# A change to a kernel

A Trainium2 kernel in Tile for eight cores. Each change is traced through the code before it is run; then its result is given, and at the end why.

## The inputs

From the reference program:

~~~python
kernel_name = 'mk_adj_preln_d4_adj_r2_61312c'
~~~

The reference program's inputs, by name, type and shape, before any split over the cores:

~~~text
x: bfloat16 [8, 1024, 256]
adj: bfloat16 [8, 1024, 1024]
nodemask: bfloat16 [8, 1024]
L0_gnn_Wqk: bfloat16 [256, 512]
L0_gnn_Wv: bfloat16 [256, 256]
L1_gnn_Wq: bfloat16 [256, 256]
L1_gnn_bq: bfloat16 [256]
L1_gnn_Wk: bfloat16 [256, 256]
L1_gnn_bk: bfloat16 [256]
L1_gnn_Wv: bfloat16 [256, 256]
L1_gnn_bv: bfloat16 [256]
L1_gnn_Wo: bfloat16 [256, 256]
L1_gnn_bo: bfloat16 [256]
L2_gnn_W1: bfloat16 [512, 256]
L2_gnn_b1: bfloat16 [512]
L2_gnn_gamma: bfloat16 [512]
L2_gnn_beta: bfloat16 [512]
L2_gnn_W2: bfloat16 [256, 512]
L2_gnn_b2: bfloat16 [256]
L3_gnn_Wq_w: bfloat16 [256, 256]
L3_gnn_Wq_b: bfloat16 [256]
L3_gnn_Wk_w: bfloat16 [256, 256]
L3_gnn_Wk_b: bfloat16 [256]
L3_gnn_Wv_w: bfloat16 [256, 256]
L3_gnn_Wv_b: bfloat16 [256]
~~~

## The kernel

This version passes the check below.

~~~python
from concourse import bass, mybir
from concourse.masks import make_identity
from concourse.replica_groups import get_cc_xor_peer_info
BF = mybir.dt.bfloat16
F32 = mybir.dt.float32
ALU = mybir.AluOpType
ACT = mybir.ActivationFunctionType
AX = mybir.AxisListType
ET = mybir.EngineType
N = 1024
D = 256
P = 128
T = N // P
H = 8
HD = D // H
L1_SCALE = 2.0 * HD ** -0.5
NEG = -3.0e38
EPS = 1e-5
LAG = 8
def input_shard_spec():
    b = ("core_a", "core_b", "hbm")
    return {"x": (b, None, None), "adj": (b, None, None), "nodemask": (b, None)}
def kernel(tc, ins, outs):
    nc = tc.nc
    with (
        tc.sbuf_pool(name="const", bufs=1) as cp,
        tc.sbuf_pool(name="work", bufs=3) as wp,
        tc.sbuf_pool(name="att", bufs=4) as ap_,
        tc.psum_pool(name="psS", bufs=2) as psS,
        tc.psum_pool(name="psB", bufs=4) as psB,
        tc.manual_schedule(engines={ET.PE, ET.Activation, ET.DVE, ET.Pool, ET.SP}),
    ):
        build(tc, nc, ins, outs[0], cp, wp, ap_, psS, psB)
PIECES = tuple((t, 1) for t in range(T))
def build(tc, nc, ins, out, cp, wp, ap_, psS, psB):
    x_in, adj_in, mask_in = ins["x"], ins["adj"], ins["nodemask"]
    V, S, G_, PE, SP = nc.vector, nc.scalar, nc.gpsimd, nc.tensor, nc.sync
    def ps_small(shape, dtype=F32):
        return psB.tile(shape, dtype, name="b")
    S.preload_act_table_set("natural_log_exp_and_others")
    xb = cp.tile([P, T, D], BF, name="xb", tag="t_xb_qT")
    xpm = cp.tile([P, T, D], BF, name="xpm", tag="t_xpm_h2")
    adjT = cp.tile([P, T, N], BF, name="adjT")
    adj = cp.tile([P, T, N], BF, name="adj", tag="t_adj_ev")
    wqkT = cp.tile([P, 4, D], BF, name="wqkT", tag="t_wqk_W1")
    w0 = cp.tile([P, 2, 2 * D], BF, name="w0", tag="t_w0_W2")
    adj_rows = adj_in[0].rearrange("(p t) k -> t p k", t=T)
    xb_src = x_in[0].rearrange("(t p) d -> p t d", p=P)
    SP.dma_start(out=xb[:, 0:4, :], in_=xb_src[:, 0:4, :])
    S.dma_start(out=xb[:, 4:8, :], in_=xb_src[:, 4:8, :])
    mrow = cp.tile([T, P], BF, name="mrow")
    S.dma_start(out=mrow[:], in_=mask_in[0].rearrange("(r p) -> r p", p=P))
    S.dma_start(out=w0[:], in_=ins["L0_gnn_Wqk"][:, :].rearrange("(a p) o -> p a o", p=P))
    for t in range(T):
        SP.dma_start_transpose(out=adjT[:, :, t * P:(t + 1) * P], in_=adj_rows[t])
    SP.dma_start(out=xpm[:], in_=x_in[0].rearrange("(p t) d -> p t d", t=T))
    def wT(name, rows, cols, tag=None):
        t = cp.tile([P, cols // P, rows], BF, name=name + "T", tag=tag or name + "T")
        SP.dma_start_transpose(out=t[:], in_=ins[name][:, :])
        return t
    WkT = wT("L1_gnn_Wk", D, D)
    WqT = wT("L1_gnn_Wq", D, D)
    adj_pm = adj_in[0].rearrange("(p t) k -> p t k", t=T)
    SP.dma_start(out=adj[:, 0:2, :], in_=adj_pm[:, 0:2, :])
    WvT = wT("L1_gnn_Wv", D, D)
    SP.dma_start(out=adj[:, 2:8, :], in_=adj_pm[:, 2:8, :])
    WoT = wT("L1_gnn_Wo", D, D)
    V3T = wT("L3_gnn_Wv_w", D, D)
    epsc = cp.tile([P, 1], F32, name="epsc")
    G_.memset(epsc[:], EPS)
    neghalf = cp.tile([P, 1], F32, name="neghalf")
    G_.memset(neghalf[:], -0.5)
    ident = cp.tile([P, P], BF, name="ident")
    make_identity(nc, ident[:])
    mpm = cp.tile([P, T], BF, name="mpm")
    G_.dma_start(out=mpm[:], in_=mask_in[0].rearrange("(p t) -> p t", t=T))
    vec = cp.tile([22, P], BF, name="vec")
    r = 0
    for v, n in [
        (ins["L1_gnn_bq"], 2), (ins["L1_gnn_bk"], 2), (ins["L1_gnn_bv"], 2),
        (ins["L2_gnn_b1"], 4), (ins["L2_gnn_gamma"], 4), (ins["L2_gnn_beta"], 4),
        (ins["L3_gnn_Wq_b"], 2), (ins["L3_gnn_Wk_b"], 2),
    ]:
        src = v[0, :] if len(v.shape) == 2 else v[:]
        G_.dma_start(out=vec[r:r + n, :], in_=src.rearrange("(r p) -> r p", p=P))
        r += n
    mpmf = cp.tile([P, T], F32, name="mpmf")
    G_.tensor_copy(mpmf[:], mpm[:])
    identf = cp.tile([P, P], F32, name="identf")
    make_identity(nc, identf[:])
    ones_mat = cp.tile([P, P], F32, name="ones_mat")
    G_.memset(ones_mat[:], 1.0)
    mean_mat = cp.tile([P, P], BF, name="mean_mat")
    G_.memset(mean_mat[:], 1.0 / 512)
    hmask = cp.tile([P, 4], F32, name="hmask")
    G_.memset(hmask[:], 0.0)
    for j in range(4):
        G_.memset(hmask[32 * j:32 * j + 32, j:j + 1], 1.0)
    def bc_load(name):
        t = cp.tile([P, D], BF, name=name + "_bc")
        G_.dma_start(out=t[:], in_=ins[name][:].partition_broadcast(P))
        return t
    Wq3 = cp.tile([P, 2, D], BF, name="Wq3")
    Wk3 = cp.tile([P, 2, D], BF, name="Wk3")
    NQ = 4
    qTz = cp.tile([P, 4, 2, NQ * P], BF, name="qTz")
    def rstd(dst, var, scale=1.0):
        S.activation(dst, var, ACT.Ln, bias=epsc[:], scale=scale)
        S.activation(dst, dst, ACT.Exp, scale=-0.5)
    def tr_pair(xn, hT, t, slots, eng="s"):
        ps = ps_small([P, 2, 2 * P], BF)
        for k in range(2):
            for a in range(2):
                PE.transpose(ps[:, a, k * P:(k + 1) * P], xn[:, t + k, a * P:(a + 1) * P], ident[:])
        if not slots:
            if eng == "v":
                V.tensor_scalar_max(hT[:, :, t * P:(t + 2) * P], ps[:], 0.0)
            else:
                S.activation(hT[:, :, t * P:(t + 2) * P], ps[:], ACT.Relu)
            return
        for a in range(2):
            o = hT[:, a, :].rearrange("p (q t) -> p t q", t=T)[:, t:t + 2, :]
            i = ps[:, a, :].rearrange("p (t q) -> p t q", t=2)
            if eng == "v":
                V.tensor_copy(o, i)
            else:
                S.copy(o, i)
    def tr_slot(xn, hT, t, n, eng):
        ps = ps_small([P, 2, n * P], BF)
        for k in range(n):
            for a in range(2):
                PE.transpose(ps[:, a, k * P:(k + 1) * P], xn[:, t + k, a * P:(a + 1) * P], ident[:])
        (V.tensor_copy if eng == "v" else S.copy)(hT[:, :, t * P:(t + n) * P], ps[:])
    def tr_pair_split(xn, hT, t):
        for a in range(2):
            ps = ps_small([P, 2, P], BF)
            for k in range(2):
                PE.transpose(ps[:, k, :], xn[:, t + k, a * P:(a + 1) * P], ident[:])
            o = hT[:, a, :].rearrange("p (q t) -> p t q", t=T)[:, t:t + 2, :]
            (V.tensor_copy if a else S.copy)(o, ps[:])
    def warm(n):
        ps = psS.tile([P, N], F32, name="s")
        for _ in range(n):
            PE.matmul(ps[:, 0:512], ident[:], xb[:, 0:2, :], start=True, stop=True)
    def stats_all(ts, src, mv):
        prev = None
        for t in ts:
            st = wp.tile([P, 6], F32, name="bnst", bufs=6)
            V.bn_stats(st[:], src(t))
            if prev is not None:
                V.bn_aggr(mv[:, prev[0], :], prev[1][:])
            prev = (t, st)
        V.bn_aggr(mv[:, prev[0], :], prev[1][:])
    def neg_mean(eng, nm, mv, rs, ts):
        if eng is V:
            V.scalar_tensor_tensor(nm[:, ts], mv[:, ts, 0], -1.0, rs[:, ts], ALU.mult, ALU.mult)
            return
        for t in range(ts.start, ts.stop):
            eng.tensor_scalar(nm[:, t:t + 1], mv[:, t, 0:1], rs[:, t:t + 1], -1.0, ALU.mult, ALU.mult)
    def relu_ln(dst, src, rs, nm, t):
        S.activation(dst, src, ACT.Relu, bias=nm[:, t:t + 1], scale=rs[:, t:t + 1])
    mv0 = cp.tile([P, T, 2], F32, name="mv0")
    rs0 = cp.tile([P, T], F32, name="rs0")
    xn0 = cp.tile([P, T, D], BF, name="xn0", tag="t_xn")
    hm = cp.tile([P, T, D], BF, name="hm", tag="t_hm_z2")
    h0T = cp.tile([P, 2, N], BF, name="h0T", tag="t_hT")
    nm0 = cp.tile([P, T], F32, name="nm0")
    maskT = cp.tile([P, T], F32, name="maskT")
    def hm0(eng, t):
        eng.tensor_scalar(hm[:, t, :], xn0[:, t, :], 0.0, maskT[:, t:t + 1], ALU.max, ALU.mult)
    def agg_mm(ps, t, js, first, last):
        for j in js:
            PE.matmul(
                ps, adjT[:, j, t * P:(t + 1) * P], hm[:, j, :], start=first and j == js[0], stop=last and j == js[-1]
            )
    def xn_v(t):
        V.tensor_scalar(
            xn0[:, t, :], xb[:, t, :], mv0[:, t, 0:1], rs0[:, t:t + 1], ALU.subtract, ALU.mult
        )
    xbt = lambda t: xb[:, t, :]
    stats_all(range(0, 4), xbt, mv0)
    rstd(rs0[:, 0:4], mv0[:, 0:4, 1])
    mps = ps_small([P, T], BF)
    PE.transpose(mps[:], mrow[:], ident[0:T, 0:T])
    wps = [ps_small([P, 2, D], BF) for _ in range(2)]
    for b in range(4):
        for a in range(2):
            PE.transpose(wps[b // 2][:, b % 2, a * P:(a + 1) * P], w0[:, a, b * P:(b + 1) * P], ident[:])
    stats_all(range(4, 6), xbt, mv0)
    neg_mean(V, nm0, mv0, rs0, slice(0, 4))
    V.tensor_copy(maskT[:], mps[:])
    stats_all(range(6, 8), xbt, mv0)
    for b in range(2):
        V.tensor_copy(wqkT[:, 2 * b:2 * b + 2, :], wps[b][:])
    relu_ln(xn0[:, 0, :], xb[:, 0, :], rs0, nm0, 0)
    relu_ln(xn0[:, 1, :], xb[:, 1, :], rs0, nm0, 1)
    rstd(rs0[:, 4:8], mv0[:, 4:8, 1])
    relu_ln(xn0[:, 2, :], xb[:, 2, :], rs0, nm0, 2)
    relu_ln(xn0[:, 3, :], xb[:, 3, :], rs0, nm0, 3)
    hm0(V, 0)
    hm0(V, 1)
    xn_v(4)
    xn_v(5)
    hm0(V, 4)
    hm0(V, 5)
    xn_v(6)
    hm0(V, 2)
    xn_v(7)
    hm0(V, 6)
    hm0(V, 7)
    hm0(V, 3)
    G_.memset(qTz[:], 0.0)
    G_.dma_start(out=w0[:, :, D:2 * D], in_=ins["L0_gnn_Wv"][:, :].rearrange("(a p) o -> p a o", p=P))
    bo_bc, b2_bc, bv3_bc = bc_load("L1_gnn_bo"), bc_load("L2_gnn_b2"), bc_load("L3_gnn_Wv_b")
    for w, n in ((Wq3, "L3_gnn_Wq_w"), (Wk3, "L3_gnn_Wk_w")):
        G_.dma_start(out=w[:], in_=ins[n][:, :].rearrange("(a p) d -> p a d", p=P))
    HT = cp.tile([P, T, N], BF, name="HT", tag="t_HT_wt3")
    HB = cp.tile([P, T, N], BF, name="HB", tag="t_HB_rr")
    x = cp.tile([P, T, D], F32, name="x")
    wl = cp.tile([P, T], F32, name="wl")
    be = cp.tile([P, T], F32, name="be")
    h0T_s = h0T[:].rearrange("p a (q t) -> p a t q", t=T)
    qts = {}
    warm(3)
    agg0 = psS.tile([P, N], F32, name="s")[:, 0:D]
    tr_pair(xn0, h0T, 0, False)
    agg_mm(agg0, 0, (0, 1), True, False)
    tr_pair(xn0, h0T, 2, False)
    agg_mm(agg0, 0, (4, 5), False, False)
    for a in range(2):
        ps = ps_small([P, D])
        for tb in range(2):
            PE.matmul(
                ps[:], wqkT[:, tb, a * P:(a + 1) * P], wqkT[:, 2 + tb, :], start=tb == 0, stop=tb == 1
            )
        S.copy(w0[:, a, 0:D], ps[:])
    tr_pair(xn0, h0T, 4, False)
    agg_mm(agg0, 0, (2, 6, 7, 3), False, True)
    tr_pair(xn0, h0T, 6, False, "v")
    def q_mm(t):
        ps = ps_small([P, D])
        for a in range(2):
            PE.matmul(ps[:], h0T_s[:, a, t, :], w0[:, a, 0:D], start=a == 0, stop=a == 1)
        qts[t] = wp.tile([P, D], F32, name="qt", tag="qt", bufs=3)
        S.activation(qts[t][:], ps[:], ACT.Copy, scale=mpmf[:, t:t + 1])
    v0 = {}
    def hb(eng, *es):
        for e in es:
            if eng is S:
                S.activation(HB[:, e, :], HT[:, e, :], ACT.Copy, scale=be[:, e:e + 1])
            else:
                eng.tensor_scalar(HB[:, e, :], HT[:, e, :], be[:, e:e + 1], 1.0, ALU.mult, ALU.mult)
    def v_mm(*ts):
        for t in ts:
            if t % 4 == 0:
                v0[t // 4] = psS.tile([P, 4, D], F32, name="s")
            for a in range(2):
                PE.matmul(v0[t // 4][:, t % 4, :], h0T_s[:, a, t, :], w0[:, a, D:2 * D], start=a == 0, stop=a == 1)
    def ht(*es):
        for e in es:
            V.tensor_scalar(
                HT[:, e, :], adjT[:, e, :], 0.0, 0.0, ALU.not_equal, ALU.add, accum_out=be[:, e:e + 1]
            )
    def be_inv(e):
        V.tensor_scalar_max(be[:, e:e + 4], be[:, e:e + 4], 1.0)
        V.reciprocal(be[:, e:e + 4], be[:, e:e + 4])
    agg1 = ps_small([P, D])[:]
    agg_mm(agg1, 1, tuple(range(T)), True, True)
    for t in range(3):
        q_mm(t)
    for t in range(T):
        ps = agg0
        if t == 1:
            ps = agg1
        elif t:
            ps = ps_small([P, D])[:] if t % 2 else psS.tile([P, N], F32, name="s")[:, 0:D]
            agg_mm(ps, t, tuple(range(T)), True, True)
        if t == 2:
            vps = ps_small([P, 22], BF)
            PE.transpose(vps[:], vec[:], ident[0:22, 0:22])
            vT = cp.tile([P, 22], F32, name="vT")
            S.copy(vT[:], vps[:])
        if 2 <= t < T - 1:
            q_mm(t + 1)
        if t == 4:
            hb(S, 2)
        junk = wp.tile([P, D], BF, name="junk", bufs=2)
        V.tensor_tensor_reduce(
            out=junk[:], in0=ps, in1=qts[t][:], scale=1.0 / 16, scalar=0.0,
            op0=ALU.mult, op1=ALU.add, accum_out=wl[:, t:t + 1],
        )
        if t == 1:
            ht(0, 1)
        if t == 2:
            ht(2, 3)
            be_inv(0)
            hb(G_, 0, 1, 3)
        if t in (3, 4):
            ht(2 * t - 2)
            ht(2 * t - 1)
    bqT, bkT, bvT = vT[:, 0:2], vT[:, 2:4], vT[:, 4:6]
    b1T, gamT, betT = vT[:, 6:10], vT[:, 10:14], vT[:, 14:18]
    b3qT = vT[:, 18:20]
    b3b = cp.tile([P, 2], BF, name="b3b")
    G_.tensor_copy(b3b[:], b3qT)
    wmx = cp.tile([P, 1], F32, name="wmx")
    V.reduce_max(wmx[:], wl[:], axis=AX.X)
    be_inv(4)
    hb(V, 7)
    hb(S, 6)
    hb(G_, 4, 5)
    v_mm(0, 1, 2, 3)
    psm = ps_small([P, P])
    PE.matmul(psm[:], wmx[:].to_broadcast([P, P]), identf[:], start=True, stop=True)
    v_mm(4, 5, 6, 7)
    ngm = cp.tile([P, 1], F32, name="ngm")
    V.tensor_reduce(ngm[:], psm[:], axis=AX.X, op=ALU.max, negate=True)
    we = cp.tile([P, T], F32, name="we")
    wes = cp.tile([P, 1], F32, name="wes")
    S.activation(we[:], wl[:], ACT.Exp, bias=ngm[:], scale=1.0, accum_out=wes[:])
    psz = ps_small([P, 1])
    PE.matmul(psz[:], ones_mat[:], wes[:], start=True, stop=True)
    sm = cp.tile([P, T], F32, name="sm")
    rz0 = cp.tile([P, 1], F32, name="rz0")
    V.reciprocal(rz0[:], psz[:])
    V.tensor_scalar_mul(sm[:], we[:], rz0[:])
    Gm = cp.tile([P, T, N], BF, name="Gm")
    left = [N - m * P for m in range(T)]
    def g_bank(*parts, ps=None):
        ps = ps_small([P, 512]) if ps is None else ps
        o = 0
        for n, (m, c0, w) in enumerate(parts):
            for e in range(T):
                PE.matmul(
                    ps[:, o:o + w], HT[:, e, m * P:(m + 1) * P], HB[:, e, c0:c0 + w], start=e == 0, stop=e == T - 1
                )
                if e < T - 1 or n < len(parts) - 1:
                    yield w / 2048
            o += w
        o = 0
        for m, c0, w in parts:
            S.copy(Gm[:, m, c0:c0 + w], ps[:, o:o + w])
            o += w
            left[m] -= w
            if left[m] == 0 and m < T - 1:
                SP.dma_start_transpose(out=Gm[:, m + 1:T, m * P:(m + 1) * P], in_=Gm[:, m, (m + 1) * P:N])
        yield w / 2048
    hn1 = cp.tile([P, T, D], BF, name="hn1", tag="t_xn")
    h1T = cp.tile([P, 2, N], BF, name="h1T", tag="t_hT")
    mv1 = cp.tile([P, T, 2], F32, name="mv1")
    rs1 = cp.tile([P, T], F32, name="rs1")
    nm1 = cp.tile([P, T], F32, name="nm1")
    kT = cp.tile([P, 2, N], BF, name="kT", tag="t_kT")
    qT = cp.tile([P, 2, N], BF, name="qT", tag="t_xb_qT")
    def nat(dst, m, half):
        return dst[:, m, :].rearrange("p (q t) -> p t q", t=T)[:, 4 * half:4 * half + 4, :]
    def proj(W, hT, m, half):
        ps = ps_small([P, 512])
        for a in range(2):
            PE.matmul(
                ps[:].rearrange("p (t q) -> p t q", t=4), W[:, a, m * P:(m + 1) * P], nat(hT, a, half),
                start=a == 0, stop=a == 1,
            )
        return ps
    def k_proj(W, bias, dst, hT, m, half, eng):
        ps = proj(W, hT, m, half)[:].rearrange("p (t q) -> p t q", t=4)
        if eng == "v":
            V.tensor_scalar_add(nat(dst, m, half), ps, bias[:, m:m + 1])
        else:
            S.activation(nat(dst, m, half), ps, ACT.Identity, bias=bias[:, m:m + 1])
    def q_proj(W, bias, dst, hT, m, half, eng):
        ps = proj(W, hT, m, half)
        o = dst[:, m, half * 512:(half + 1) * 512]
        if eng == "v":
            V.tensor_scalar_add(o, ps[:], bias[:, m:m + 1])
        else:
            S.activation(o, ps[:], ACT.Identity, bias=bias[:, m:m + 1])
    def q_strips(j, t, n):
        js = slice(32 * j, 32 * j + 32)
        b = (t % NQ) * P
        G_.dma_start(out=qTz[js, j, :, b:b + n * P], in_=qT[js, :, t * P:(t + n) * P])
    def q_mask(h):
        G_.tensor_scalar(
            qTz[:, h % 4, h // 4, 0:P], qT[:, h // 4, 0:P], hmask[:, h % 4:h % 4 + 1], 1.0, ALU.mult, ALU.mult
        )
    sts = {}
    def s_mm(u):
        t, h = u // H, u % H
        sts[u] = psS.tile([P, N], F32, name="s")
        for half in range(2):
            hs = slice(half * 512, (half + 1) * 512)
            PE.matmul(sts[u][:, hs], qTz[:, h % 4, h // 4, (t % NQ) * P:(t % NQ + 1) * P], kT[:, h // 4, hs], start=True, stop=True)
    bst = {}
    def ln1_add(*ts):
        for k in ts:
            V.scalar_tensor_tensor(
                x[:, k, :], v0[k // 4][:, k % 4, :], sm[:, k:k + 1], xpm[:, k, :], ALU.mult, ALU.add
            )
    def ln1_add_pool(k):
        S.activation(x[:, k, :], v0[k // 4][:, k % 4, :], ACT.Copy, scale=sm[:, k:k + 1])
        G_.tensor_add(x[:, k, :], x[:, k, :], xpm[:, k, :])
    def ln1_hv(*ks):
        for k in ks:
            V.tensor_scalar(hn1[:, k, :], x[:, k, :], mv1[:, k, 0:1], rs1[:, k:k + 1], ALU.subtract, ALU.mult)
        for k in ks:
            V.tensor_scalar_max(hn1[:, k, :], hn1[:, k, :], 0.0)
    def ln1_bn(t):
        for k in (t, t + 1):
            bst[k] = wp.tile([P, 6], F32, name="bnst", bufs=6)
            V.bn_stats(bst[k][:], x[:, k, :])
    def ln1_ag(t):
        for k in (t, t + 1):
            V.bn_aggr(mv1[:, k, :], bst[k][:])
        rstd(rs1[:, t:t + 2], mv1[:, t:t + 2, 1])
    def ln1_h(t):
        neg_mean(G_, nm1, mv1, rs1, slice(t, t + 2))
        for k in (t, t + 1):
            relu_ln(hn1[:, k, :], x[:, k, :], rs1, nm1, k)
    dnc = cp.tile([P, T], F32, name="dnc")
    dnr = cp.tile([P, N], F32, name="dnr")
    dn_ps = []
    def dn_part(t):
        if t == 0:
            dn_ps.append(ps_small([P, T]))
        for e in range(T):
            PE.matmul(
                dn_ps[0][:, t:t + 1], HT[:, e, t * P:(t + 1) * P], adjT[:, e, 0:1], start=e == 0, stop=e == T - 1
            )
    dnw = cp.tile([P, 2, T], F32, name="dnw")
    def dn_col():
        V.tensor_single_scalar(dnw[:, 1, :], dnw[:, 0, :], 0.0, ALU.is_gt)
        V.tensor_scalar_max(dnc[:], dnw[:, 0, :], 1e-37)
        V.reciprocal(dnc[:], dnc[:])
        G_.tensor_mul(dnc[:], dnc[:], dnw[:, 1, :])
    def dn_row(half):
        ps = ps_small([P, 512])
        for k in range(4):
            t = half * 4 + k
            PE.matmul(
                ps[:, k * P:(k + 1) * P], dnc[:, t:t + 1].to_broadcast([P, P]), identf[:], start=True, stop=True
            )
            if k == 3:
                S.copy(dnr[:, half * 512:(half + 1) * 512], ps[:])
            yield 0.26
    M3 = cp.tile([P, 2, D], BF, name="M3")
    b3T = cp.tile([P, 2], F32, name="b3T")
    c1 = cp.tile([P, D], F32, name="c1")
    bvb = cp.tile([P, 2, P], BF, name="bvb")
    G_.tensor_copy(bvb[:], bvT.unsqueeze(2).to_broadcast([P, 2, P]))
    def fold_mm(ps):
        for m in range(2):
            for o in range(2):
                PE.matmul(
                    ps[:, 512 + m * D:512 + (m + 1) * D], Wq3[:, o, m * P:(m + 1) * P], Wk3[:, o, :],
                    start=o == 0, stop=o == 1,
                )
        for a in range(2):
            PE.matmul(ps[:, 0:D], bvb[:, a, :], WoT[:, a, :], start=a == 0, stop=a == 1)
        for m in range(2):
            for o in range(2):
                PE.matmul(
                    ps[:, D + m:D + m + 1], Wk3[:, o, m * P:(m + 1) * P], b3b[:, o:o + 1], start=o == 0, stop=o == 1
                )
    def fold_copy(ps):
        S.copy(c1[:], ps[:, 0:D])
        S.copy(b3T[:], ps[:, D:D + 2])
        S.copy(M3[:], ps[:, 512:1024].rearrange("p (m d) -> p m d", m=2))
    def c1_jobs():
        pool_jobs.append(lambda: G_.tensor_add(c1[:], c1[:], bo_bc[:]))
        for t in range(T):
            pool_jobs.append(lambda t=t: G_.tensor_add(x[:, t, :], x[:, t, :], c1[:]))
    def q_late(m):
        q_proj(WqT, bqT, qT, h1T, m, 1, "s")
        yield 0.5
    for t in range(4, T):
        ln1_add_pool(t)
    g0 = g_bank((0, 0, 512))
    for _ in g0:
        pass
    for t in range(T):
        dn_part(t)
    ln1_add(0, 1)
    ln1_bn(0)
    ln1_add(2)
    ln1_ag(0)
    ln1_add(3)
    ln1_bn(2)
    ln1_h(0)
    ln1_ag(2)
    ln1_bn(4)
    S.copy(dnw[:, 0, :], dn_ps[0][:])
    neg_mean(G_, nm1, mv1, rs1, slice(2, 4))
    ln1_ag(4)
    relu_ln(hn1[:, 2, :], x[:, 2, :], rs1, nm1, 2)
    ln1_bn(6)
    v1 = cp.tile([P, T, H, HD + 1], BF, name="v1", tag="t_v")
    G_.memset(v1[:, :, :, HD:HD + 1], 1.0)
    W2c = cp.tile([P, 4, D + 1], BF, name="W2c")
    gb = cp.tile([P, 2, 4, P], BF, name="gb", tag="t_hm_z2")
    gamb, betb = gb[:, 0], gb[:, 1]
    G_.tensor_copy(betb, betT.unsqueeze(2).to_broadcast([P, 4, P]))
    G_.tensor_scalar_mul(gamb, gamT.unsqueeze(2).to_broadcast([P, 4, P]), 1.0 / 512)
    G_.memset(W2c[:, :, D:D + 1], 1.0 / 512)
    def v_proj(kt2, eng):
        ps = ps_small([P, 2, D])
        for k in range(2):
            for a in range(2):
                PE.matmul(
                    ps[:, k, :], h1T[:, a, (2 * kt2 + k) * P:(2 * kt2 + k + 1) * P], WvT[:, a, :], start=a == 0, stop=a == 1
                )
        o, i = v1[:, 2 * kt2:2 * kt2 + 2, :, 0:HD], ps[:].rearrange("p k (h d) -> p k h d", h=H)
        if eng == "v":
            at(now[0] + 1, V.tensor_copy, o, i)
        else:
            S.copy(o, i)
    ln1_ag(6)
    relu_ln(hn1[:, 3, :], x[:, 3, :], rs1, nm1, 3)
    ln1_hv(4, 5)
    ln1_hv(6, 7)
    tr_pair(hn1, h1T, 0, True, "v")
    fold = psS.tile([P, N], F32, name="s")
    fold_mm(fold)
    warm(2)
    tr_pair(hn1, h1T, 2, True)
    warm(1)
    tr_pair(hn1, h1T, 4, True)
    warm(1)
    tr_pair_split(hn1, h1T, 6)
    k_proj(WkT, bkT, kT, h1T, 0, 0, "s")
    k_proj(WkT, bkT, kT, h1T, 0, 1, "s")
    fold_copy(fold)
    ps = proj(WqT, h1T, 0, 0)
    for h in range(4):
        V.tensor_scalar(
            qTz[:, h, 0, 0:P], ps[:, 0:P], bqT[:, 0:1], hmask[:, h:h + 1], ALU.add, ALU.mult
        )
    S.activation(qT[:, 0, 0:512], ps[:], ACT.Identity, bias=bqT[:, 0:1])
    s_mm(0)
    s_mm(1)
    dn_col()
    q_proj(WqT, bqT, qT, h1T, 1, 0, "s")
    k_proj(WkT, bkT, kT, h1T, 1, 0, "s")
    W1T = wT("L2_gnn_W1", 2 * D, D, "t_wqk_W1")
    W2T = wT("L2_gnn_W2", D, 2 * D, "t_w0_W2")
    wt = cp.tile([P, 2, D], F32, name="wt")
    w2g = {}
    def w2_col(hb_, step):
        if step == 0:
            w2g[hb_] = wp.tile([P, D], F32, name="w2g", tag="qt", bufs=3)
            G_.tensor_scalar_mul(w2g[hb_][:], W2T[:, hb_, :], gamT[:, hb_:hb_ + 1])
        else:
            G_.tensor_sub(W2c[:, hb_, 0:D], w2g[hb_][:], wt[:, 0, :])
    def w2_fold():
        ps = ps_small([P, 2, D])
        for k, l in ((0, gamb), (1, betb)):
            for hb_ in range(4):
                PE.matmul(ps[:, k, :], l[:, hb_, :], W2T[:, hb_, :], start=hb_ == 0, stop=hb_ == 3)
            if k:
                S.copy(wt[:], ps[:])
                for hb_ in range(4):
                    slow_jobs.insert(2 * hb_, lambda hb_=hb_: w2_col(hb_, 0))
                    slow_jobs.insert(2 * hb_ + 1, lambda hb_=hb_: w2_col(hb_, 1))
            yield 0.52
    h2 = cp.tile([P, T, D], BF, name="h2", tag="t_xpm_h2")
    mv2 = cp.tile([P, T, 2], F32, name="mv2")
    rs2 = cp.tile([P, T, 2], F32, name="rs2")
    pts, ptTs, pvs, pbank, tmp = {}, {}, {}, {}, {}
    def unit(u):
        t = u // H
        prod = ap_.tile([P, N], F32, name="prod")
        mx = wp.tile([P, 2], F32, name="mx", bufs=6)
        V.tensor_tensor_reduce(
            out=prod[:], in0=sts[u][:], in1=adj[:, t, :], scale=L1_SCALE, scalar=NEG,
            op0=ALU.mult, op1=ALU.max, accum_out=mx[:, 0:1],
        )
        G_.tensor_scalar(mx[:, 1:2], mx[:, 0:1], -1.0, 1.0, ALU.mult, ALU.mult)
        if u % 2 == 0:
            pts[u // 2] = ap_.tile([P, 2, N], BF, name="pt", bufs=3)
        pt = pts[u // 2]
        S.activation(pt[:, u % 2, :], prod[:], ACT.Exp, bias=mx[:, 1:2], scale=1.0)
        if u % 2 and u < NU - 1:
            ptT = ap_.tile([P, 16, P], BF, name="ptT", bufs=4)
            ptTs[u // 2] = ptT
            SP.dma_start_transpose(out=ptT[:], in_=pt[:].rearrange("p a k -> p (a k)"))
    def pv_unit(u):
        t, h = u // H, u % H
        if h == 0:
            pbank[t] = ps_small([P, 512])
            pvs[t] = pbank[t][:, 0:H * (HD + 1)].rearrange("p (h d) -> p h d", h=H)
        ptT = ptTs[u // 2]
        for kb in range(T):
            PE.matmul(
                pvs[t][:, h], ptT[:, (u % 2) * T + kb, :], v1[:, kb, h, :], start=kb == 0, stop=kb == T - 1
            )
    def late(t):
        return t >= T - 3
    def fin_r(t):
        rz = wp.tile([P, H], F32, name="rz")
        V.reciprocal(rz[:], pvs[t][:, :, HD])
        tmp[t] = rz
    def fin_a(t):
        if t >= T - 2:
            fin_r(t)
        rz = tmp[t]
        ctx = wp.tile([P, D], BF, name="ctx")
        V.tensor_tensor(
            ctx[:].rearrange("p (h d) -> p h d", h=H), pvs[t][:, :, 0:HD],
            rz[:].unsqueeze(2).to_broadcast([P, H, HD]), op=ALU.mult,
        )
        tmp[t] = ctx
    def fin_b(t):
        ctx = tmp[t]
        cps = pbank[t][:, 384:512].bitcast(BF).rearrange("p (a q) -> p a q", a=2)
        for a in range(2):
            PE.transpose(cps[:, a, :], ctx[:, a * P:(a + 1) * P], ident[:])
        ctxT = wp.tile([P, 2, P], BF, name="ctxT")
        S.copy(ctxT[:], cps)
        tmp[t] = ctxT
    def fin_c(t):
        ctxT = tmp[t]
        ops = pbank[t][:, 0:D]
        for a in range(2):
            PE.matmul(ops, ctxT[:, a, :], WoT[:, a, :], start=a == 0, stop=a == 1)
        tmp[t] = ops
    def fin_c2(t):
        V.tensor_tensor(x[:, t, :], tmp[t], x[:, t, :], op=ALU.add)
    def fin_d(t):
        st = wp.tile([P, 6], F32, name="bnst", bufs=6)
        V.bn_stats(st[:], x[:, t, :])
        tmp[t] = st
    def fin_e(t):
        V.bn_aggr(mv2[:, t, :], tmp[t][:])
        r0 = rs2[:, t, 0:1]
        if late(t):
            rstd(r0, mv2[:, t, 1:2])
        else:
            pool_jobs.append(lambda: pool_rstd(t))
            for k in range(2):
                pool_jobs.append(lambda k=k: pool_h2(t, k))
            slow_jobs.append(lambda: fin_g(t))
            slow_jobs.append(lambda: fin_h(t))
    def pool_rstd(t):
        r0 = rs2[:, t, 0:1]
        G_.tensor_scalar(r0, mv2[:, t, 1:2], 1.0, EPS, ALU.mult, ALU.add)
        G_.tensor_tensor(r0, r0, neghalf[:], op=ALU.pow)
        G_.tensor_scalar(rs2[:, t, 1:2], mv2[:, t, 0:1], -1.0, 1.0, ALU.mult, ALU.mult)
    def pool_h2(t, step):
        if step == 0:
            G_.tensor_scalar(h2[:, t, :], x[:, t, :], rs2[:, t, 1:2], rs2[:, t, 0:1], ALU.add, ALU.mult)
        else:
            G_.tensor_scalar_max(h2[:, t, :], h2[:, t, :], 0.0)
    def fin_f1(t):
        tmp[t] = wp.tile([P, D], F32, name="xc", tag="qt", bufs=3)
        V.tensor_scalar(tmp[t][:], x[:, t, :], mv2[:, t, 0:1], 0.0, ALU.subtract, ALU.max)
    def fin_f2(t):
        V.tensor_scalar_mul(h2[:, t, :], tmp[t][:], rs2[:, t, 0:1])
    def fin_g(t):
        G_.tensor_add(x[:, t, :], x[:, t, :], h2[:, t, :])
    def fin_h(t):
        G_.tensor_add(x[:, t, :], x[:, t, :], b2_bc[:])
    NU = T * H
    jobs = {}
    pool_jobs, slow_jobs = [], []
    def at(u, fn, *args):
        jobs.setdefault(u, []).append((fn, args))
    fills = [g_bank((0, 512, 512)), g_bank((1, 128, 512))]
    fills += [g_bank((1, 640, 384), (3, 896, 128)), q_late(0), q_late(1), dn_row(0), g_bank((2, 256, 512)), dn_row(1)]
    fills += [g_bank((2, 768, 256), (6, 768, 256)), w2_fold(), g_bank((3, 384, 512)), g_bank((4, 512, 512))]
    fills += [g_bank((5, 640, 384), (7, 896, 128))]
    def q_strip_job(*args):
        pool_jobs.append(lambda: q_strips(*args))
    ended = [-9, -9]
    cur = []
    credit = [0.0]
    def fill(u, budget):
        credit[0] = min(credit[0] + budget, max(budget, 0.5))
        while credit[0] > 0:
            if not cur:
                if not fills or u < ended[-2] + 4:
                    return
                cur.append(fills.pop(0))
            c = next(cur[0], None)
            if c is None:
                ended.append(u)
                cur.clear()
            else:
                credit[0] -= c
    now = [0]
    at(0, k_proj, WkT, bkT, kT, h1T, 1, 1, "s")
    for h, u in ((4, 1), (5, 1), (6, 2), (7, 3)):
        at(u, q_mask, h)
    for n in range(4):
        at(n + 3, v_proj, n, "vsss"[n])
    for j in range(4):
        at(3, q_strip_job, j, 1, 1)
        at(7, q_strip_job, j, 2, 2)
        at(24, q_strip_job, j, 4, 2)
        at(33, q_strip_job, j, 6, 2)
    at(8, c1_jobs)
    room = [0.38] * (NU + 16)
    for t in range(T - 1):
        last = t * H + 7 + LAG
        for fn, d, r in (
            (fin_r, 1, 0.1), (fin_a, 2, 0.3), (fin_b, 3, -0.13), (fin_c, 5, -0.26), (fin_c2, 6, 0.3), (fin_d, 7, 0.3), (fin_e, 8, 0)
        ):
            if last + d < NU:
                at(last + d, fn, t)
                room[last + d] += r
    for u in range(5, NU):
        jobs.setdefault(u, []).insert(0, (fill, (u, room[u])))
    oP = {}
    pieces = [(0, hf, j) for j in range(5) for hf in range(2)]
    pieces += [(1, hf, j) for j in range(5) for hf in range(2)]
    pieces += [(dd, hf, j) for j in range(5, T) for hf in range(2) for dd in range(2)]
    def conv1(n):
        for _ in range(n):
            dd, hf, j = pieces.pop(0)
            if dd == 0 and j == 0:
                oP[0, hf] = ps_small([P, 512])[:]
            if (dd, hf, j) == (1, 0, 0):
                st = psS.tile([P, N], F32, name="s")
                for k in range(2):
                    oP[1, k] = st[:, k * 512:(k + 1) * 512]
            PE.matmul(
                oP[dd, hf], h2[:, j, dd * P:(dd + 1) * P], Gm[:, j, hf * 512:(hf + 1) * 512],
                start=j == 0, stop=j == T - 1,
            )
    for u in range(NU):
        now[0] = u
        unit(u)
        if 1 <= u < NU - 1:
            s_mm(u + 1)
        if u >= LAG:
            pv_unit(u - LAG)
        done = 0
        while done < len(jobs.get(u, [])):
            fn, args = jobs[u][done]
            fn(*args)
            done += 1
        if u < NU - 1 and (pool_jobs or slow_jobs):
            (pool_jobs or slow_jobs).pop(0)()
        if u >= 54 and not fills and not cur and u % 2 == 0:
            conv1(2)
    assert not fills and not cur and not pool_jobs
    wt3 = cp.tile([P, T, N], BF, name="wt3", tag="t_HT_wt3")
    for j in range(T):
        SP.dma_start(
            out=wt3[16 * j:16 * j + 16, :, :], in_=adjT[:, j, :]
        )
    ptL = ap_.tile([P, 16, P], BF, name="ptT", bufs=4)
    ptTs[NU // 2 - 1] = ptL
    tr = psS.tile([P, 2, T, P], BF, name="s")
    def pe_tr(u):
        k = u % 2
        for kb in range(T):
            PE.transpose(tr[:, k, kb, :], pts[u // 2][:, k, kb * P:(kb + 1) * P], ident[:])
        V.tensor_copy(ptL[:, 8 * k:8 * k + 8, :], tr[:, k])
    a, b, c = T - 3, T - 2, T - 1
    fin_a(b)
    pe_tr(NU - 2)
    conv1(len(pieces) - 20)
    fin_b(b)
    pv_unit(NU - 8)
    pv_unit(NU - 7)
    conv1(1)
    pe_tr(NU - 1)
    fin_c(b)
    fin_c2(b)
    pv_unit(NU - 6)
    pv_unit(NU - 5)
    conv1(1)
    pv_unit(NU - 4)
    pv_unit(NU - 3)
    pv_unit(NU - 2)
    pv_unit(NU - 1)
    fin_a(c)
    conv1(2)
    fin_b(c)
    fin_d(b)
    fin_f1(a)
    fin_e(b)
    fin_f2(a)
    conv1(2)
    fin_c(c)
    fin_c2(c)
    fin_f1(b)
    fin_d(c)
    fin_f2(b)
    fin_e(c)
    fin_f1(c)
    fin_f2(c)
    conv1(len(pieces))
    for job in slow_jobs:
        job()
    for t in (a, b):
        fin_g(t)
        fin_h(t)
    oT = cp.tile([P, 2, N], BF, name="oT", tag="t_xb_qT")
    rr = cp.tile([P, 8, N], BF, name="rr", tag="t_HB_rr")
    z2 = cp.tile([P, T, D], BF, name="z2", tag="t_hm_z2")
    sv = cp.tile([P, T, 2], F32, name="sv")
    sr = cp.tile([P, T], F32, name="sr")
    for half in range(2):
        hs = slice(half * 512, (half + 1) * 512)
        for dd in range(2):
            V.tensor_mul(oT[:, dd, hs], oP[dd, half], dnr[:, hs])
    def w1_mm(m, half):
        hs = slice(half * 512, (half + 1) * 512)
        ps = ps_small([P, 512])
        for a in range(2):
            PE.matmul(ps[:], W1T[:, a, m * P:(m + 1) * P], oT[:, a, hs], start=a == 0, stop=a == 1)
        if m == 2 and half == 0:
            V.tensor_scalar(rr[:, m, hs], ps[:], b1T[:, m:m + 1], 0.0, ALU.add, ALU.max)
        else:
            S.activation(rr[:, m, hs], ps[:], ACT.Relu, bias=b1T[:, m:m + 1])
        (G_ if m == 0 else V).tensor_mul(rr[:, 4 + m, hs], rr[:, m, hs], rr[:, m, hs])
    def z_pair(t, ps):
        for k in range(2):
            ts_ = slice((t + k) * P, (t + k + 1) * P)
            for hb_ in range(4):
                PE.matmul(ps[k][:, 0:D + 1], rr[:, hb_, ts_], W2c[:, hb_, :], start=hb_ == 0, stop=hb_ == 3)
        for k in range(2):
            ts_ = slice((t + k) * P, (t + k + 1) * P)
            for n, hb_ in enumerate((1, 2, 3, 0)):
                PE.matmul(
                    ps[k][:, D + 1:D + 2], rr[:, 4 + hb_, ts_], mean_mat[:, 0:1], start=n == 0, stop=n == 3
                )
        for k in range(2):
            V.tensor_copy(sv[:, t + k, :], ps[k][:, D:D + 2])
    def z_var(t):
        nv = wp.tile([P, 2], F32, name="nv")
        V.tensor_mul(nv[:], sv[:, t:t + 2, 0], sv[:, t:t + 2, 0])
        for k in range(2):
            V.tensor_scalar(sv[:, t + k, 1:2], sv[:, t + k, 1:2], nv[:, k:k + 1], 0.0, ALU.subtract, ALU.max)
        rstd(sr[:, t:t + 2], sv[:, t:t + 2, 1])
    def z_norm(t, ps):
        for k in range(2):
            V.scalar_tensor_tensor(
                z2[:, t + k, :], ps[k][:, 0:D], sr[:, t + k:t + k + 1], wt[:, 1, :], ALU.mult, ALU.add
            )
    def warm_b(n):
        ps = psS.tile([P, N], F32, name="s")
        for _ in range(n):
            PE.matmul(ps[:, 0:512], ident[:], Gm[:, 0, 0:512], start=True, stop=True)
    for m in range(4):
        w1_mm(m, 0)
    for m in range(4):
        w1_mm(m, 1)
    fin_g(c)
    fin_h(c)
    zps = {}
    for g in range(4):
        if g >= 2:
            zps[g] = [ps_small([P, D + 2])[:] for _ in range(2)]
        else:
            st = psS.tile([P, 2, 512], F32, name="s")
            zps[g] = [st[:, k, :] for k in range(2)]
        z_pair(2 * g, zps[g])
        z_var(2 * g)
        if g:
            z_norm(2 * g - 2, zps[g - 1])
    z_norm(6, zps[3])
    warm_b(4)
    hn3 = cp.tile([P, T, D], BF, name="hn3", tag="t_xn")
    h3T = cp.tile([P, 2, N], BF, name="h3T", tag="t_hT")
    mv3 = cp.tile([P, T, 2], F32, name="mv3")
    rs3 = cp.tile([P, T], F32, name="rs3")
    nm3 = cp.tile([P, T], F32, name="nm3")
    st3 = {}
    def conv2(t):
        ps = ps_small([P, D])
        for j in range(T):
            PE.matmul(ps[:], Gm[:, j, t * P:(t + 1) * P], z2[:, j, :], start=j == 0, stop=j == T - 1)
        V.scalar_tensor_tensor(x[:, t, :], ps[:], dnc[:, t:t + 1], x[:, t, :], ALU.mult, ALU.add)
        st3[t] = wp.tile([P, 6], F32, name="bnst", bufs=6)
        V.bn_stats(st3[t][:], x[:, t, :])
    def ln3_pair(t):
        for k in (t, t + 1):
            V.bn_aggr(mv3[:, k, :], st3[k][:])
        rstd(rs3[:, t:t + 2], mv3[:, t:t + 2, 1])
        neg_mean(G_, nm3, mv3, rs3, slice(t, t + 2))
        for k in (t, t + 1):
            relu_ln(hn3[:, k, :], x[:, k, :], rs3, nm3, k)
    q3 = cp.tile([P, 2, N], BF, name="q3", tag="t_xb_qT")
    v3 = cp.tile([P, T, D + 1], BF, name="v3", tag="t_v")
    G_.memset(v3[:, :, D:D + 1], 1.0)
    def ln3_a(t):
        V.bn_aggr(mv3[:, t, :], st3[t][:])
        rstd(rs3[:, t:t + 1], mv3[:, t, 1:2])
        st3[t] = wp.tile([P, D], F32, name="xc", tag="qt", bufs=3)
        V.tensor_scalar(st3[t][:], x[:, t, :], mv3[:, t, 0:1], 0.0, ALU.subtract, ALU.max)
    def ln3_b(t):
        V.tensor_scalar_mul(hn3[:, t, :], st3[t][:], rs3[:, t:t + 1])
    def q3_proj(m, half):
        ps = ps_small([P, 512])
        cs = slice(half * 512, (half + 1) * 512)
        for a in range(2):
            PE.matmul(ps[:], M3[:, a, m * P:(m + 1) * P], h3T[:, a, cs], start=a == 0, stop=a == 1)
        S.activation(q3[:, m, cs], ps[:], ACT.Identity, bias=b3T[:, m:m + 1])
    for t in range(T):
        conv2(t)
        if t in (1, 3, 5):
            ln3_pair(t - 1)
        if t in (4, 6):
            tr_slot(hn3, h3T, t - 4, 2, "s")
        if t == 6:
            ln3_a(6)
    ln3_b(6)
    tr_slot(hn3, h3T, 4, 2, "s")
    q3_proj(0, 0)
    ln3_a(7)
    q3_proj(1, 0)
    ln3_b(7)
    def scores3(q, g):
        qs = slice(q * 256, (q + 1) * 256)
        ks = slice(g * 4, g * 4 + 4)
        st = psS.tile([P, 4, 256], F32, name="s")
        for kk in range(4):
            kt = g * 4 + kk
            for a in range(2):
                PE.matmul(st[:, kk, :], h3T[:, a, kt * P:(kt + 1) * P], q3[:, a, qs], start=a == 0, stop=a == 1)
        ex = wp.tile([P, 4, 256], BF, name="ex", tag="ex", bufs=2)
        S.activation(ex[:], st[:], ACT.Exp)
        V.tensor_mul(wt3[:, ks, qs], ex[:], wt3[:, ks, qs])
    def v3_proj(k2, eng):
        ps = ps_small([P, 2, D])
        for k in range(2):
            kt = 2 * k2 + k
            for a in range(2):
                PE.matmul(ps[:, k, :], h3T[:, a, kt * P:(kt + 1) * P], V3T[:, a, :], start=a == 0, stop=a == 1)
        (V.tensor_copy if eng == "v" else S.copy)(v3[:, 2 * k2:2 * k2 + 2, 0:D], ps[:])
    v3_proj(0, "v")
    v3_proj(1, "s")
    tr_slot(hn3, h3T, 6, 1, "v")
    scores3(0, 0)
    tr_slot(hn3, h3T, 7, 1, "v")
    scores3(1, 0)
    v3_proj(2, "s")
    for t in range(T):
        G_.tensor_add(x[:, t, :], x[:, t, :], bv3_bc[:])
    evA = cp.tile([P, 8, 4, D], BF, name="evA", tag="t_HB_rr")
    evB = cp.tile([P, 8, 4, D], BF, name="evB", tag="t_adj_ev")
    ev = []
    for t0, n in PIECES:
        e = (evB if t0 >= 4 else evA)[:].rearrange("p r t d -> p (r t d)")
        o = t0 % 4 * 8 * D
        ev.append(e[:, o:o + 8 * n * D].rearrange("p (r f) -> p r f", r=8))
    oq = cp.tile([P, T * D], BF, name="oq", tag="t_xpm_h2")
    out_v = out[:, :, :].rearrange("b (p t) d -> p b t d", t=T)
    with tc.collective(replica_groups=[list(range(8))], shared_outs=[evA[:], evB[:]], sems=9) as cc:
        def pv3(t):
            ps = ps_small([P, D + 1])
            for kt in range(T):
                PE.matmul(ps[:], wt3[:, kt, t * P:(t + 1) * P], v3[:, kt, :], start=kt == 0, stop=kt == T - 1)
            rz = wp.tile([P, 1], F32, name="rz3")
            V.reciprocal(rz[:], ps[:, D:D + 1])
            V.scalar_tensor_tensor(
                oq[:, t * D:(t + 1) * D], ps[:, 0:D], rz[:], x[:, t, :], ALU.mult, ALU.add
            )
            for q, (t0, n) in enumerate(PIECES):
                if t == t0 + n - 1:
                    send(q)
        def send(q):
            t0, n = PIECES[q]
            mine = oq[:, t0 * D:(t0 + n) * D]
            if q >= 6:
                own(S, q)
            for arm in tc.SwitchCoreId([ET.Pool], n=128):
                r = arm.logical % 8
                if r == 0:
                    if q == 0:
                        cc.wait_entry_barrier(synchronizes=[ev[q]])
                else:
                    to = get_cc_xor_peer_info(arm.logical, r)
                    cc.remote_dma(
                        ev[q][:, r, :], mine, remote_sem=cc.sems[q], pid=to.peer_pid,
                        routing_id=to.peer_routing_id, dma_engine_mask=to.peer_dma_mask, local_sem=cc.sems[8],
                    )
        def own(eng, q):
            t0, n = PIECES[q]
            mine = oq[:, t0 * D:(t0 + n) * D]
            eng.dma_start(out=out_v[:, 0, t0:t0 + n, :], in_=mine.rearrange("p (t d) -> p t d", t=n))
        def store(q):
            t0, n = PIECES[q]
            if q < 6:
                own(SP, q)
            for arm in tc.SwitchCoreId([ET.Pool, ET.SP], n=128):
                if arm.logical % 8 == 0:
                    inc = sum(
                        bin(get_cc_xor_peer_info(arm.logical + r, r).peer_dma_mask).count("1") for r in range(1, 8)
                    )
                    cc.wait_inc(cc.sems[q], inc, acquire=[ev[q]])
                    for bs in (slice(1, 4), slice(4, 8)):
                        SP.dma_start(
                            out=out_v[:, bs, t0:t0 + n, :],
                            in_=ev[q][:, bs, :].rearrange("p b (t d) -> p b t d", t=n),
                        )
        scores3(0, 1)
        v3_proj(3, "v")
        scores3(1, 1)
        q3_proj(0, 1)
        pv3(0)
        q3_proj(1, 1)
        pv3(1)
        scores3(2, 0)
        pv3(2)
        store(0)
        scores3(2, 1)
        pv3(3)
        store(1)
        scores3(3, 0)
        pv3(4)
        store(2)
        scores3(3, 1)
        pv3(5)
        store(3)
        pv3(6)
        pv3(7)
        for q in range(4, 8):
            store(q)
        for arm in tc.SwitchCoreId([ET.Pool], n=128):
            r = arm.logical % 8
            if r:
                mask = get_cc_xor_peer_info(arm.logical, r).peer_dma_mask
                cc.wait_inc(
                    cc.sems[8], len(PIECES) * bin(mask).count("1"), acquire_for_writing=[oq[:]], block_collective=True
                )
~~~

## The check

Each version is built for the chip and then run in the instruction-level simulator with its race detector on. The run must end, and the outputs must be finite and agree with the reference within bounds. A version can fail by a data race, a semaphore race, a deadlock, NaN or inf, wrong values, a read of memory that it has not written, or a refusal by the build. The simulator fills memory that was never written with NaN and refuses most reads of bytes that still belong to an earlier tile. Tile gives a tile its slot at its first write; tiles of one tag take their slots in the order in which the code first writes them, while other ready work may be reordered; a deadlock over slots is found when the kernel is built. The race detector takes semaphore waits and drains, with what follows from them, as order. Queue order serves between TensorE's matmuls and transposes, except in the row-tile case below; on another engine it does not order a compute instruction's write after an earlier compute instruction's read, whatever the distance. It also counts as data races, when nothing orders them, two engines on one PSUM bank and 32-partition quadrant, reads included; two matmuls from different row tiles of one tiling mode into one bank and quadrant; and two Pool instructions in which different Q7 cores both read or both write the same 16 partitions, the cores being counted from each operand's start partition. A wait on an engine's compute instruction covers its earlier compute instructions. Most reads of SBUF or PSUM bytes last written under another tensor's name are refused, padding included.

## Change 1, to the kernel above

~~~diff
--- before.py
+++ after.py
@@ -624,6 +624,10 @@
         tmp[t] = ops
     def fin_c2(t):
         V.tensor_tensor(x[:, t, :], tmp[t], x[:, t, :], op=ALU.add)
+    def fin_o(t):
+        o = wp.tile([P, D], F32, name="xc", tag="qt", bufs=3)
+        S.copy(o[:], tmp[t])
+        pool_jobs.insert(0, lambda: G_.tensor_add(x[:, t, :], x[:, t, :], o[:]))
     def fin_d(t):
         st = wp.tile([P, 6], F32, name="bnst", bufs=6)
         V.bn_stats(st[:], x[:, t, :])
@@ -701,7 +705,7 @@
     for t in range(T - 1):
         last = t * H + 7 + LAG
         for fn, d, r in (
-            (fin_r, 1, 0.1), (fin_a, 2, 0.3), (fin_b, 3, -0.13), (fin_c, 5, -0.26), (fin_c2, 6, 0.3), (fin_d, 7, 0.3), (fin_e, 8, 0)
+            (fin_r, 1, 0.1), (fin_a, 2, 0.3), (fin_b, 3, -0.13), (fin_c, 5, -0.26), (fin_o, 6, 0), (fin_d, 8, 0.3), (fin_e, 9, 0)
         ):
             if last + d < NU:
                 at(last + d, fn, t)
~~~

### Trace

1. Hunk one adds `fin_o(t)`: a new tile under work tag `qt` (bufs=3, [P, D] F32, the size already used there), a ScalarE copy of `tmp[t]`, and a Pool add into `x[:, t, :]` inserted at the front of `pool_jobs`. Hunk two schedules `fin_o` at offset 6 in place of `fin_c2`, moves `fin_d` from 7 to 8 and `fin_e` from 8 to 9, and changes the `room` entries at 6 to 8.

2. Are the operands legal? `tmp[t]` is `ops = pbank[t][:, 0:D]`, F32 in PSUM, read by ScalarE. The Pool add sees `x`, `x` and `o`, all in SBUF. The Trainium skill says in its PSUM page that GpSimd cannot touch PSUM; here it does not.

3. Is the Pool add traced before `fin_d`? For t=0, `last = 15`: `fin_o` runs at u=21 inside the jobs loop, and in the same trip `(pool_jobs or slow_jobs).pop(0)()` takes the inserted add. `bn_stats` follows at 23. For t=2 the numbers are 37 and 39; for t=5, 61 and 63. The guard `u < NU - 1` admits 61. Tile sees write before read each time.

4. Could the closure take a wrong `t` or `o`? Both are locals of one `fin_o` call, so each lambda keeps its own. The c1 additions to `x` are also Pool adds: nine jobs queued at u=8 after eight strip jobs, one popped per trip from u=3, so they are finished near u=20, before the first `fin_o`.

5. Does tag `qt` jam? `o` is written and consumed in one trip. A `w2g` tile lives from step 0 to step 1 of `w2_col`, and a `fin_o` may fall between, making two live of three slots. After the loop `xc` tiles are read by `fin_f2` soon after `fin_f1`. No cycle of slot waits appears.

6. Does the assert `not fills and not cur and not pool_jobs` still hold? Fill costs: eight banks at 2.0, two `q_late` at 0.5, two `dn_row` at 1.04, `w2_fold` 1.04, in all about 20.1. Budget: 59 trips at 0.38 gives 22.4, plus six blocks of 0.1+0.3-0.13-0.26+0.3 = 0.31, about 24.3 (before, 26.1). The `ended[-2] + 4` test stalls a few trips around the short fills, a loss of perhaps 1.5. About two units remain. Pool jobs from `fin_e(4)` come at u=56 and drain by 58, so that part holds too.

7. Which calls pass `if last + d < NU`? NU is 64. For t=4, `last = 47`: `fin_d` at 55, `fin_e` at 56. For t=5, `last = 55`: `fin_o` at 61, `fin_d` at 63, `fin_e` at 64. The test 64 < 64 is false, so `fin_e(5)` is not scheduled. Previously it sat at 63. For t=6, `last = 63`, nothing is scheduled either way, and the tail handles it.

8. Does the tail make up for it? There `a, b, c = T - 3, T - 2, T - 1` is 5, 6, 7. The calls are `fin_e(b)` and `fin_e(c)`; for `a` only `fin_f1(a)`, `fin_f2(a)`, `fin_g(a)` and `fin_h(a)`. The only writers of `mv2[:, 5, :]` and `rs2[:, 5, 0:1]` are `fin_e(5)` (`V.bn_aggr(mv2[:, t, :], ...)`, then `rstd(r0, ...)`) and, for non-late t, `pool_rstd`, which is queued only from `fin_e`. Neither runs for 5.

9. What reads them? `fin_f1(5)` executes `V.tensor_scalar(tmp[t][:], x[:, t, :], mv2[:, t, 0:1], 0.0, ...)`, and `fin_f2(5)` multiplies by `rs2[:, t, 0:1]`. Both tiles have their own tag in `cp` with bufs=1, so those columns have never held any write. The simulator supplies NaN there. From there `h2[:, 5, :]` feeds `conv1` with j=5 and every output.

10. Anything earlier? The copy in `fin_o` reads `pbank[t]` after the `fin_c` matmuls on it, a dependency Tile tracks; the post-loop piece counts stay valid, since 32 pieces less at most ten leave more than 20. No fault of that kind was found.

11. Forecast: the certain fault on every schedule is the dropped `fin_e(5)`, so `fin_f1(5)` reads columns of `mv2` that nothing wrote, followed by the same in `rs2`. The fault is a read of never-written memory; it may be reported through the NaN that fills it, which is the nearest alternative. The fill margin of step 6 is only a lesser possibility.

Verdict before the run: it reads memory that it has not written, or goes out of bounds (chance of passing: 3 in 100).

### Result

The version read memory that it had not written, or went out of bounds.

~~~text
concourse.bass_interp.WorkerFailure: Worker process crashed during simulation: 1 (exit code 1), 2 (exit code 1), 3 (exit code 1), 4 (exit code 1), 5 (exit code 1), 6 (exit code 1), 7 (exit code 1), 8 (exit code 1)
Worker 1 raised RuntimeError: Attempt to read data for sbuf tensor mv2_738 (id: 108) accessed memory that's uninitialized
(The other workers' errors are in this exception's `raised`, and on stderr.)
~~~

## Trying a fix

Steps 7 to 9 of the trace found this fault. The uninitialized `mv2_738` is `mv2`, first read unwritten by `fin_f1(5)`, because `fin_e(5)` moved to trip 64 and fails `last + d < NU`. The tail must supply `fin_e(a)` after `fin_d(5)` at 63 and before `fin_f1(a)`.

~~~diff
--- before.py
+++ after.py
@@ -761,4 +761,5 @@
         V.tensor_copy(ptL[:, 8 * k:8 * k + 8, :], tr[:, k])
     a, b, c = T - 3, T - 2, T - 1
+    fin_e(a)
     fin_a(b)
     pe_tr(NU - 2)
~~~

At the end of the loop `tmp[5]` still holds the statistics tile of `fin_d(5)`. Since `late(5)` is true, `fin_e(a)` writes both `mv2[:, 5, :]` and `rs2[:, 5, 0:1]` directly, before `fin_f1(a)` and `fin_f2(a)`, and queues no Pool job. It allocates no tile, so slot counts stay. The build already passed its assert. What remains is a race or wrong value hidden behind the early stop, which the recounted order of the other jobs makes unlikely. Chance of passing: 88 in 100.

The patched version passed the check.

The run confirms that the added `fin_e(a)` closes the unwritten read of `mv2` and leaves nothing else that the check reports; the patched version was not run on a chip. It cures the fault and keeps `fin_o` for tiles 0 to 5. `fin_e(5)` now comes just after the loop, not at trip 63 as in the kernel before change 1. That the reader is `fin_f1(5)` comes from the code, since the message names no instruction.

## Why change 1 failed

The deciding rule is in the code: `if last + d < NU:` silently drops a stage whose trip reaches 64, and the tail must then perform it. Before the change, offset 8 put `fin_e(5)` at trip 63, the last one that passes, so the tail needed only `fin_e(b)` and `fin_e(c)`.

A chip would be harmed too (not run): by the code, tile 5's mean and scale would be whatever those bytes held.

The trace in hindsight. The forecast was right. Step 7 decided it, by testing the new trip against `NU`; step 8 ruled out the tail as a rescue and step 9 named the first reader. The recount of step 6 agrees: the fills cost 20.12, the budget is 22.42 plus 6 × 0.31, or 24.28, against 26.08 before; in step 10, 32 pieces less 10 leave 22. The "perhaps 1.5" stall loss in step 6 was an estimate, but the workers reached simulation, so the assert over `fills`, `cur` and `pool_jobs` held and no slot deadlock stopped the build. The patched version passes with `fin_o` at offset 6 for tiles 0 to 5, which clears the copy and the Pool add there. Its `fin_e(a)` writes the `rs2` column as well, so the second unwritten read is gone too.

To carry over. When a change delays a stage in a schedule that drops entries past a bound, compute the new trip number for every tile near the bound, here tile 5 and not the last one, and check that the tail code performs every needed stage the bound now drops.
